# Gated recurrence, four attention layers, feed-forward and expert mixture over four sequences

A Trainium2 kernel in raw Bass, and a series of changes to it. Each change is traced through the code, then its result is given.

The kernel takes four sequences of 512 tokens, one per turn, through a gated recurrence, four attentions (WINDOW, ALIBI, MASKED, CAUSAL), a feed-forward layer and a mixture of eight experts. Each engine has its own instruction stream, and the sync, tensor, scalar and vector streams walk the same list from `steps_of(kind)`: "S" scores, "P" and "M" the split maximum, "T" key-major scores and their exp, "V" the value sums in `bank(3)`, and "N" the normalised heads in `ot`. `project_out` then multiplies `ot` by the output weights into banks 4 and 5, which the vector engine reads through `z(t)`. Counting semaphores order the engines, and `Events.at` and `Events.prior` turn a place in the program into a target count. The expert work of the preceding sequence is slotted between these steps through `fill`, on banks 6 and 7.

## The inputs

The reference program's inputs, by name, type and shape:

~~~text
x: float32 [4, 512, 256]
ctx_1024: float32 [4, 512, 256]
fside_BxSxS2_0: float32 [4, 512, 512]
mask_BxSxS2_ik1: int32 [4, 512, 512]
L0_attn_a_param: float32 [256]
L0_attn_w_in: float32 [8, 32, 32]
L0_attn_w_a: float32 [8, 32, 32]
L0_xattn_in_proj_w: float32 [768, 256]
L0_xattn_in_proj_b: float32 [768]
L0_xattn_out_w: float32 [256, 256]
L0_xattn_out_b: float32 [256]
L0_ffn_W_fc: float32 [1024, 256]
L0_ffn_b_fc: float32 [1024]
L0_ffn_A_fc: float32 [16, 256]
L0_ffn_B_fc: float32 [1024, 16]
L0_ffn_W_proj: float32 [256, 1024]
L0_ffn_b_proj: float32 [256]
L0_ffn_A_proj: float32 [16, 1024]
L0_ffn_B_proj: float32 [256, 16]
L1_attn_in_proj_weight: float32 [768, 256]
L1_attn_in_proj_bias: float32 [768]
L1_attn_out_proj_weight: float32 [256, 256]
L1_attn_out_proj_bias: float32 [256]
L1_xattn_wq_k: float32 [256, 256]
L1_xattn_wq_b: float32 [256]
L1_xattn_wk_k: float32 [256, 256]
L1_xattn_wk_b: float32 [256]
L1_xattn_wv_k: float32 [256, 256]
L1_xattn_wv_b: float32 [256]
L1_xattn_wo_k: float32 [256, 256]
L1_xattn_wo_b: float32 [256]
L1_ffn_g1: float32 [256]
L1_ffn_Wq: float32 [256, 256]
L1_ffn_Wdkv: float32 [256, 128]
L1_ffn_Wuk: float32 [128, 256]
L1_ffn_Wuv: float32 [128, 256]
L1_ffn_Wo: float32 [256, 256]
L1_ffn_g2: float32 [256]
L1_ffn_gate_w: float32 [256, 8]
L1_ffn_w1: float32 [8, 256, 512]
L1_ffn_w2: float32 [8, 512, 256]
~~~

## The kernel

This version passes the check below. Parts that the changes do not touch are left out, as marked.

~~~python
import concourse.bass as bass
from concourse import mybir
from contextlib import ExitStack
F32 = mybir.dt.float32
BF16 = mybir.dt.bfloat16
I32 = mybir.dt.int32
ALU = mybir.AluOpType
ACT = mybir.ActivationFunctionType
AX = mybir.AxisListType
P = 128
NB, S, D = 4, 512, 256
H, HD = 16, 16
NT = S // P
NC = D // P
G, J = 4, 4
F = 1024
NF = F // P
R = 16
LAT = 128
NE, EH = 8, 512
NH = EH // P
BANK = 512
QSCALE = 0.25
LN_EPS, RMS_EPS = 1e-5, 1e-6
LORA_SCALING = 2.0
QMAX = 127.0
ROUND = 1.5 * 2.0 ** 23
NEG = -998244352.0
LOWEST = -3.0e38
RMAX = bass.bass_isa.ReduceOp.max
Q_PARTS = (0, 0, 1, 1, 0, 2)
K_PARTS = (0, 1, 0, 1, 2, 0)
ROWS = len(Q_PARTS) * HD
Q_SLOPE = ROWS
K_SLOPE = ROWS + 3
ALL_ROWS = ROWS + 9
CLAMPED = {h: (0 if h < 7 else 1 if h < 9 else 2, 3 if h % 2 == 0 else 2) for h in range(11)}
CLAMP_AT = {}
# ... lines 39 to 42 left out
CLAMP_COLS = _at
PACK = [
# ... lines 45 to 54 left out
PACK_COLS = _at
QKVO = 3 * NC * D + G * D
CONST = {"ident": 0, "tri_q": P, "tri_k": 2 * P}
CONST_COLS = 3 * P
WINDOW, ALIBI, MASKED, CAUSAL = range(4)
STEPS = {WINDOW: 1, ALIBI: NT, MASKED: NT, CAUSAL: NT}
KINDS = (WINDOW, ALIBI, MASKED, CAUSAL)
QUADS_BEFORE = {WINDOW: 0, ALIBI: G, MASKED: G * 5, CAUSAL: G * 9}
QUADS = G * 13
def corrections(h, q):
    first, n = CLAMPED.get(h, (NT, 0))
    return [(d, CLAMP_AT[h] + m * (S - first * P) + (d - first) * P) for d in range(first, q + 1) for m in range(n)]
def steps_of(kind):
    n, out = STEPS[kind], []
    ahead = [("S", g, s, pair) for g in range(G) for s in range(n) for pair in range(2)]
    waiting = []
    def scores(count):
        for _ in range(min(count, len(ahead))):
            out.append(ahead.pop(0))
            _, g, s, pair = out[-1]
            tick()
            if (s, pair) == (n - 1, 1):
                out.append(("P", g, 0, 0))
                waiting.append([M_AFTER[kind], ("M", g, 0, 0)])
    def tick():
        for entry in waiting:
            entry[0] -= 1
        while waiting and waiting[0][0] <= 0:
            out.append(waiting.pop(0)[1])
    scores(2 * n + LEAD[kind])
    for g in range(G):
        for s in range(n):
            for pair in range(2):
                while waiting and waiting[0][1][1] <= g:
                    out.append(waiting.pop(0)[1])
                out.append(("T", g, s, pair))
                tick()
                scores(1)
            if s > 0:
                out.append(("V", g, s - 1, 0))
            elif g > 0:
                out.append(("V", g - 1, n - 1, 0))
                out.append(("N", g - 1, 0, 0))
    return out + [("V", G - 1, n - 1, 0), ("N", G - 1, 0, 0)]
LEAD = {WINDOW: 2, ALIBI: 4, MASKED: 4, CAUSAL: 4}
M_AFTER = {WINDOW: 1, ALIBI: 2, MASKED: 2, CAUSAL: 2}
EXPERT_WORK = [("up", 0, 0)]
for _e in range(NE):
    EXPERT_WORK += [("up", _e, m) for m in range(1, NH)]
    EXPERT_WORK += [("up", _e + 1, 0)] if _e + 1 < NE else []
    EXPERT_WORK += [("down", _e, m) for m in range(NT // 2)]
ITEMS = len(EXPERT_WORK)
ITEM_AT = {w: k for k, w in enumerate(EXPERT_WORK)}
EH_SLOTS = NH + 1
EXPERT_BANKS = (6, 7)
TAIL_BANKS = (6, 7, 0, 1)
def fill_plan():
    plan, at = {}, 0
    def put(place, n):
        nonlocal at
        n = min(n, ITEMS - at)
        plan[place] = (at, at + n)
        at += n
# ... lines 118 to 133 left out
FILL = {"load": 2, "gates": 2, "norm": 1, "xt": 0, "project": 3,
        "after": {WINDOW: (("V", 0, 0),), ALIBI: (("V", 1, 0), ("V", 3, 0)), MASKED: (("V", 0, 0), ("V", 2, 0)), CAUSAL: (("V", 1, 0),)}}
PLAN, FINAL = fill_plan()
assert FINAL[0] in ("attend", "project") and FINAL[1] == 3, FINAL
CATCH_UP = {"load", FINAL} | {(what, a) for what in ("xt", "project") for a in range(len(KINDS))}
class Events:
    def __init__(self, ctx, nc, name, per_turn, once=0):
        self.sem = ctx.enter_context(nc.semaphore(name))
        self.per_turn, self.once, self.name = per_turn, once, name
    def at(self, turn, count):
        return turn * self.per_turn + (self.once + count)
    def prior(self, turn, count):
        return turn * self.per_turn + (self.once + count - self.per_turn)
class Steps:
    def __init__(self, counted):
        self.counted, self.count, self.turn = counted, 0, None
    def one(self):
        self.count += 1
        return 1
    def so_far(self):
        return self.count if self.turn is None else self.counted.at(self.turn, self.count)
    def begin(self, turn):
        if self.turn is None:
            assert self.count == self.counted.once, (self.counted.name, "once", self.count)
        self.count, self.turn = 0, turn
    def end(self):
        assert self.count == self.counted.per_turn, (self.counted.name, "per turn", self.count)
VECTOR_ONCE, VECTOR_TURN = 25, 177
ACT_ONCE, ACT_TURN = 3, 1
def decoder(nc, ins, out):
    ctx = ExitStack()
    with ctx:
        def sb(name, shape, dt=F32):
            return ctx.enter_context(nc.sbuf_tensor(name, shape, dt))
        def events(name, per_turn, once=0):
            return Events(ctx, nc, name, per_turn, once)
        pack = sb("pack", [P, PACK_COLS])
        const = sb("const", [P, CONST_COLS], BF16)
        x = sb("x", [P, NT, D])
        y = sb("y", [P, NT, D])
        xt = sb("xt", [P, NC, S])
        ct = sb("ct", [P, NC, S])
        qs = sb("qs", [P, H, S], BF16)
        ks = sb("ks", [P, H, S], BF16)
        va = sb("va", [P, NT, H, 32])
        ones = sb("ones", [P, 32])
        ot = sb("ot", [P, G, S])
        big = sb("big", [P, 4 * J * S])
        side = sb("side", [P, max(CLAMP_COLS // 2, 2 * NT * S + NT * S // 2)])
        wa = sb("wa", [P, 2, QKVO])
        w1 = sb("w1", [P, 2, NC, EH])
        w2 = sb("w2", [P, 2, NH, D])
        ht = sb("ht", [P, NC, S])
        eh = sb("eh", [P, EH_SLOTS, S])
        ys = sb("ys", [P, NT, D])
        mx = sb("mx", [P, G, NT, J])
        mr = sb("mr", [P, NT, J])
        mp = sb("mp", [P, G, NT, 3, J], BF16)
# ... lines 192 to 206 left out
        ps = ctx.enter_context(nc.psum_tensor("ps", [P, 8 * BANK], F32))
        def bank(b, n=1):
            return ps[:, b * BANK:(b + n) * BANK]
        def attention_weights(a):
            at, out = wa[:, a % 2, :], []
            for n, c in enumerate((NC, NC, NC, G)):
                out.append(at[:, n * NC * D:(n * NC + c) * D].rearrange("p (c n) -> p c n", c=c))
            return out
        def w(name):
            at, n = PACK_AT[name]
            return pack[:, at:at + n]
        def w3(name, a):
            return w(name).rearrange("p (a n) -> p a n", a=a)
        def part(at, *dims):
            n = 1
            for d in dims:
                n *= d
            v = big[:, at:at + n]
            if len(dims) == 2:
                return v.rearrange("p (a b) -> p a b", a=dims[0])
            return v.rearrange("p (a b c) -> p a b c", a=dims[0], b=dims[1])
# ... lines 228 to 234 left out
            "p (o i c s) -> p o i c s", o=2, i=3, c=NC)
        hid = part(0, NF, S)
        prob = part(0, 4, J, S)
        rank = big[:, 7168:7168 + 2 * NT * NE * NE].rearrange("p (a n) -> p a n", a=2)
        qtmp = big[:, 0:2048]
        lora = big[0:R, 2048:2048 + 2 * (D + F)]
        clamp = side[:, 0:CLAMP_COLS // 2].bitcast(BF16)
        grp = side[:, 0:NT * S].rearrange("p (a s) -> p a s", a=NT)
        neg = side[:, NT * S:2 * NT * S].rearrange("p (a s) -> p a s", a=NT)
        negt = side[:, 2 * NT * S:2 * NT * S + NT * S // 2].bitcast(BF16).rearrange(
            "p (a s) -> p a s", a=NT)
        rinv = xt[:, 0, :]
        recip = y[:, 2:4, :].rearrange("p a n -> p (a n)")
        identf = w("ident")
        identb = const[:, CONST["ident"]:CONST["ident"] + P]
        tri_q = const[:, CONST["tri_q"]:CONST["tri_q"] + P]
        tri_k = const[:, CONST["tri_k"]:CONST["tri_k"] + P]
        s_w = events("weights_loaded", 0, 16)
        s_c = events("constants_loaded", 0, 16 * 5)
        s_set = events("buffers_set", 0, 4)
        s_amax = events("weight_max", 0, 2)
        s_amaxall = events("weight_max_everywhere", 0, 2)
        s_lora = events("lora_product", 0, 4)
        s_loraused = events("lora_used", 0, 4)
        s_sp = events("softplus_exp", 0, 2)
        s_prep = events("weights_prepared", 0, 1)
        s_x = events("inputs_loaded", 16 * 2)
        s_alibi = events("alibi_loaded", 16 * 2)
        s_side = events("group_and_mask_loaded", 16 * 3)
        s_vec = events("vector_steps", VECTOR_TURN, VECTOR_ONCE)
        s_act = events("scalar_steps", ACT_TURN, ACT_ONCE)
        s_gates = events("gates_ready", 1)
# ... lines 267 to 289 left out
        s_op = events("operands_loaded", 16 * 12 * 4)
        s_va = events("values_ready", 4)
        s_s = events("scores_ready", J * QUADS)
        s_max = events("maximum_taken", J * QUADS)
        s_mp = events("maximum_split", 4 * G)
        s_mt = events("maximum_transposed", 4 * G)
        s_mc = events("maximum_copied", 4 * G)
        s_md = events("maximum_in_operand", 16 * 4 * G)
        s_t = events("key_major_ready", J * QUADS)
        s_exp = events("exp_done", J * QUADS)
        s_pg = events("grouped_ready", 2 * G * NT)
        s_pv = events("values_summed", QUADS)
        s_o = events("heads_normalised", 4 * G)
        s_h = events("hidden_ready", NF)
        s_hc = events("hidden_done", NF)
        s_item = events("expert_product", ITEMS)
        s_th = events("expert_tanh", NE * NH)
        s_done = events("expert_item_done", ITEMS)
        s_router = events("router_ready", 1)
        s_dif = events("router_shifted", 1)
        s_rexp = events("router_exp", 1)
        s_w1 = [events(f"expert_up_{i}_loaded", 16 * NE // 2) for i in range(2)]
        s_w2 = [events(f"expert_down_{i}_loaded", 16 * NE // 2) for i in range(2)]
        s_wa = [events(f"attention_weights_{i}_loaded", 16 * 2) for i in range(2)]
        s_ss = events("squares_summed", 2)
        s_out = events("stored", 16)
        def quad(kind, g, s):
            return QUADS_BEFORE[kind] + g * STEPS[kind] + s
        block = ctx.enter_context(nc.Block())
        @block.sync
        def _(sp):
# ... lines 321 to 326 left out
            def weights_up(turn, e):
                sp.dma_start(w1[:, e % 2, :, :], ins["w1"][e]).then_inc(s_w1[e % 2].sem, 16)
            def weights_down(turn, e):
                sp.dma_start(w2[:, e % 2, :, :], ins["w2"][e]).then_inc(s_w2[e % 2].sem, 16)
            def expert_items(turn, first, end):
                for k in range(first, end):
                    what, e, m = EXPERT_WORK[k]
                    if what == "up" and m == NH - 1 and e + 2 < NE:
                        sp.wait_ge(s_item.sem, s_item.prior(turn, k + 1))
                        weights_up(turn, e + 2)
                    if what == "down" and m == NT // 2 - 1 and e + 2 < NE:
                        sp.wait_ge(s_item.sem, s_item.prior(turn, k + 1))
                        weights_down(turn, e + 2)
            def store(turn, place):
                sp.wait_ge(s_final.sem, s_final.prior(turn, NT))
                sp.dma_start(place, ys[:, :, :]).then_inc(s_out.sem, 16)
            def sequence(turn, filled):
                def one(name):
                    return ins[name][bass.ds(turn, 1)].rearrange("a p n m -> (a p) n m")
                def fill(place):
                    if filled:
                        expert_items(turn, *PLAN[place])
                        if place == FINAL:
                            store(turn, o_out)
                def weights(a):
                    sp.dma_start(wa[:, a % 2, :], ins["attention"][a]).then_inc(s_wa[a % 2].sem, 16)
                x_in, c_in = one("x"), one("c")
                if filled:
                    o_out = out[bass.ds(turn - 1, 1)].rearrange("a p n m -> (a p) n m")
                sp.dma_start(xt[:, :, :], x_in).then_inc(s_x.sem, 16)
                sp.dma_start(ct[:, :, :], c_in).then_inc(s_x.sem, 16)
                weights(0)
# ... lines 359 to 364 left out
                for a, kind in enumerate(KINDS):
                    if kind in (ALIBI, MASKED):
                        sp.wait_ge(s_z.sem, s_z.at(turn, NT * 2 * a))
                        weights(a + 1)
                    if kind == ALIBI:
                        sp.wait_ge(s_pv.sem, s_pv.at(turn, QUADS_BEFORE[ALIBI]))
                        sp.dma_start(qs[Q_SLOPE:Q_SLOPE + 3, :, :], ins["q_rows"]).then_inc(s_alibi.sem, 16)
                    if kind == MASKED:
                        sp.wait_ge(s_pv.sem, s_pv.at(turn, QUADS_BEFORE[MASKED]))
                        sp.dma_start(neg.bitcast(I32), m_in).then_inc(s_side.sem, 16)
                        sp.dma_start(grp.bitcast(I32), mt_in).then_inc(s_side.sem, 16)
# ... lines 376 to 379 left out
                            sp.wait_ge(s_p[i].sem, s_p[i].at(turn, 2 * a + o + 1))
                            for slot in range(6):
                                if slots[slot] == i:
                                    sp.dma_start(dst[slot * HD:(slot + 1) * HD, :, :], parts[:, o, i, :, :])\
                                      .then_inc(s_op.sem, 16)
                    at = Q_SLOPE + 6 if kind == ALIBI else ROWS
                    fill(("xt", a))
                    fill(("project", a))
                    for k, (what, g, s, half_) in enumerate(steps_of(kind)):
                        if what == "M":
                            sp.wait_ge(s_mc.sem, s_mc.at(turn, G * a + g + 1))
                            sp.dma_start(qs[at:at + 3, J * g:J * g + J, :], mrow[:, :]).then_inc(s_md.sem, 16)
                        fill(("attend", a, k))
                    fill(("norm", a))
                    if a == 0:
                        fill("ffn_norm")
                    if a == 2:
                        fill("rms")
                sp.wait_ge(s_xt.sem, s_xt.at(turn, 6))
                for e in range(2):
                    weights_up(turn, e)
                    weights_down(turn, e)
            sequence(0, False)
            with sp.Fori(1, NB) as turn:
                sequence(turn, True)
# ... lines 405 to 408 left out
        def _(pe):
            def product(dst, lhs_rhs):
                for i, (lhs, rhs) in enumerate(lhs_rhs):
                    ins_ = pe.matmul(dst, lhs, rhs, start=(i == 0), stop=(i == len(lhs_rhs) - 1))
                return ins_
# ... lines 414 to 446 left out
            def sequence(turn, filled):
                def fill(place):
                    if filled:
                        expert_items(turn, *PLAN[place], EXPERT_BANKS)
# ... lines 451 to 459 left out
                for t in range(NT):
                    for c in range(NC):
                        i = pe.transpose(ps[:, 4 * BANK + t * D + c * P:4 * BANK + t * D + (c + 1) * P],
                                         xt[:, c, t * P:(t + 1) * P], identf)
                    i.then_inc(s_z.sem, 1)
                fill("rg")
                def to_feature_major(n, norm, src):
                    for t in range(NT):
                        pe.wait_ge(s_norm.sem, s_norm.at(turn, NT * norm + t + 1))
                        for c in range(NC):
                            i = pe.transpose(ps[:, (2 + c) * BANK + t * P:(2 + c) * BANK + (t + 1) * P],
                                             src[:, t, c * P:(c + 1) * P], identf)
                    i.then_inc(s_xtp.sem, 1)
                    pe.wait_ge(s_xt.sem, s_xt.at(turn, n + 1))
# ... lines 474 to 486 left out
                def attend(a, kind):
# ... lines 488 to 493 left out
                    for k, (what, g, s, pair) in enumerate(steps_of(kind)):
# ... lines 495 to 551 left out
                                        width = S - d * P
                                        col = CLAMP_AT[h] + p * width
                                        i = pe.matmul(dst[:, (d + s) * P:S], identb, clamp[:, col:col + S - (d + s) * P],
                                                      start=False, stop=(m == len(fixed) - 1))
                                i.then_inc(s_t.sem, 1)
                                key += 1
                        elif what == "V":
                            q_ = quad(kind, g, s)
                            pe.wait_ge(s_exp.sem, s_exp.at(turn, J * (q_ + 1)))
                            if kind == MASKED:
                                pe.wait_ge(s_pg.sem, s_pg.at(turn, 2 * (NT * g + s + 1)))
                            if s == 0 and (a or g):
                                pe.wait_ge(s_o.sem, s_o.at(turn, G * a + g))
                            slot = q_ % 2 if kind == MASKED else q_ % 3
                            first, last = s == 0, s == STEPS[kind] - 1
                            if kind == WINDOW:
                                for q in range(NT):
                                    t = slice(q * P, (q + 1) * P)
                                    for n in range(J):
                                        i = pe.matmul(bank(3)[32 * n:32 * n + 32, t], va[:, q, J * g + n, :],
                                                      prob[:, slot, n, t], start=True, stop=True, tile_position=(0, 32 * n))
                            elif kind == MASKED:
                                for n in range(J):
                                    pe.matmul(bank(3)[32 * n:32 * n + 32, :], ones[:, :], prob[:, slot, n, :],
                                              start=first, stop=False, tile_position=(0, 32 * n), skip_group_check=True)
                                for n in range(J):
                                    i = pe.matmul(bank(3)[32 * n:32 * n + 16, :], va[:, s, J * g + n, 0:HD],
                                                  prob[:, 2 + slot, n, :], start=False, stop=last,
                                                  tile_position=(0, 32 * n), skip_group_check=True)
                            else:
                                lo = s * P if kind == CAUSAL else 0
                                for n in range(J):
                                    i = pe.matmul(bank(3)[32 * n:32 * n + 32, lo:S], va[:, s, J * g + n, :],
                                                  prob[:, slot, n, lo:S], start=first, stop=last, tile_position=(0, 32 * n))
                            i.then_inc(s_pv.sem, 1)
                    fill(("attend", a, k))
                def project_out(a):
                    wo = attention_weights(a)[3]
                    pe.wait_ge(s_o.sem, s_o.at(turn, G * (a + 1)))
                    for t in range(NT):
                        i = product(ps[:, 4 * BANK + t * D:4 * BANK + (t + 1) * D],
                                    [(ot[:, g, t * P:(t + 1) * P], wo[:, g, :]) for g in range(G)])
                        i.then_inc(s_z.sem, 1)
                    fill(("norm", a))
                to_feature_major(0, 0, x)
                fill(("xt", 0))
                project(0, xt, ct)
                fill(("project", 0))
                attend(0, WINDOW)
                project_out(0)
                to_feature_major(1, 1, x)
                fc, proj = w3("fc", NC), w3("proj", NF)
                for m in range(NF):
                    if m >= 4:
                        pe.wait_ge(s_hc.sem, s_hc.at(turn, m - 3))
# ... lines 607 to 609 left out
                for t in range(NT):
                    i = product(ps[:, 4 * BANK + t * D:4 * BANK + (t + 1) * D],
                                [(hid[:, m, t * P:(t + 1) * P], proj[:, m, :]) for m in range(NF)])
                    i.then_inc(s_z.sem, 1)
                fill("ffn_norm")
                to_feature_major(2, 2, x)
# ... lines 616 to 628 left out
                to_feature_major(4, 5, y)
                product(bank(0), [(w3("m_lat", NC)[:, n, :], xt[:, n, :]) for n in range(NC)]).then_inc(s_lat.sem, 1)
                pe.wait_ge(s_latc.sem, s_latc.at(turn, 1))
                lat = ct[:, 0:1, :]
# ... lines 633 to 647 left out
        def _(act):
# ... lines 649 to 651 left out
            act.wait_ge(s_act.sem, step.so_far())
            act.activation(small[:, 4:6], small[:, 2:4], ACT.Copy, bias=1.0).then_inc(s_act.sem, step.one())
            act.wait_ge(s_act.sem, step.so_far())
            act.activation(small[:, 6:8], small[:, 4:6], ACT.Ln).then_inc(s_act.sem, step.one())
            act.wait_ge(s_prep.sem, 1)
            def expert_items(turn, first, end, ring):
                for k in range(first, end):
                    what, e, m = EXPERT_WORK[k]
                    if what == "up":
                        act.wait_ge(s_item.sem, s_item.prior(turn, k + 1))
                        act.activation(eh[:, (NH * e + m) % EH_SLOTS, :], bank(ring[k % len(ring)]), ACT.Tanh, scale=0.5)\
                           .then_inc(s_th.sem, 1)
            def sequence(turn, filled):
                step.begin(turn)
                def fill(place):
                    if filled:
                        expert_items(turn, *PLAN[place], EXPERT_BANKS)
# ... lines 669 to 681 left out
                fill("rg")
                def copy_xt(n, dst=xt):
                    act.wait_ge(s_xtp.sem, s_xtp.at(turn, n + 1))
                    act.activation(dst[:, :, :].rearrange("p c s -> p (c s)"), bank(2, 2), ACT.Copy).then_inc(s_xt.sem, 1)
                def squares():
                    for t in range(NT):
                        i = act.activation(big[:, 6144 + t * D:6144 + (t + 1) * D], x[:, t, :], ACT.Square, accum_out=ve[:, t:t + 1])
                    return i
                def split(a, qb, kb):
                    for o, (b, scale) in enumerate(((qb, QSCALE), (kb, 1.0))):
                        act.wait_ge(s_proj.sem, s_proj.at(turn, 3 * a + o + 1))
                        for c in range(NC):
                            bias = b[:, c:c + 1] if b is not None else 0.0
                            i = act.activation(parts[:, o, 0, c, :], bank(2 * o + c), ACT.Identity, bias=bias, scale=scale)
                        i.then_inc(s_p[0].sem, 1)
                        for c in range(NC):
                            bias = b[:, c:c + 1] if b is not None else 0.0
                            i = act.activation(qk[:, o, c, :], bank(2 * o + c), ACT.Identity, bias=bias, scale=scale)
                        i.then_inc(s_f.sem, 1)
                def attend(a, kind):
                    key = J * QUADS_BEFORE[kind]
                    for k, (what, g, s, pair) in enumerate(steps_of(kind)):
                        if k:
                            fill(("attend", a, k - 1))
                        if what == "M":
                            act.wait_ge(s_mt.sem, s_mt.at(turn, G * a + g + 1))
                            if a or g:
                                act.wait_ge(s_md.sem, s_md.at(turn, 16 * (G * a + g)))
                            act.activation(mrow[:, :], bank(2)[0:3 * J, :].bitcast(BF16)[:, 0:S], ACT.Copy)\
                               .then_inc(s_mc.sem, 1)
                        elif what == "T":
                            q_ = quad(kind, g, s)
                            ring = 2 if kind == MASKED else 3
                            slot = q_ % ring
                            if pair == 0 and q_ - ring >= QUADS_BEFORE[kind]:
                                act.wait_ge(s_pv.sem, s_pv.at(turn, q_ - ring + 1))
                            lo = s * P if kind == CAUSAL else 0
                            for n in (2 * pair, 2 * pair + 1):
                                act.wait_ge(s_t.sem, s_t.at(turn, key + 1))
                                act.activation(prob[:, slot, n, lo:S], bank(4 + key % 2)[:, lo:S], ACT.Exp)\
                                   .then_inc(s_exp.sem, 1)
                                key += 1
                    fill(("attend", a, k))
# ... lines 725 to 751 left out
                act.wait_ge(s_lat.sem, s_lat.at(turn, 1))
                act.activation(ct[:, 0, :], bank(0), ACT.Copy).then_inc(s_latc.sem, 1)
                fill(("xt", 3))
                split(3, None, None)
# ... lines 756 to 769 left out
        def _(pool):
            pool.memset(va[:, :, :, :].rearrange("p t h n -> p (t h n)"), 1.0).then_inc(s_set.sem, 1)
            pool.memset(ones[:, 0:HD], 0.0).then_inc(s_set.sem, 1)
            pool.memset(ones[:, HD:32], 1.0).then_inc(s_set.sem, 1)
            pool.memset(small[:, 14:15], 0.25).then_inc(s_set.sem, 1)
            for n in range(2):
                pool.wait_ge(s_amax.sem, n + 1)
# ... lines 777 to 779 left out
            def final_inverse_root(turn):
                pool.wait_ge(s_fvar.sem, s_fvar.prior(turn, 1))
                pool.tensor_tensor(frstd[:, :], fve[:, :], half[:, :], ALU.pow).then_inc(s_frstd.sem, 1)
            def sequence(turn, filled):
                def inverse_root(n):
                    pool.wait_ge(s_var.sem, s_var.at(turn, n + 1))
                    pool.tensor_tensor(rstd[:, :], ve[:, :], half[:, :], ALU.pow).then_inc(s_rstd.sem, 1)
                def add_bias(n, name):
                    pool.wait_ge(s_xtp.sem, s_xtp.at(turn, n + 1))
                    pool.tensor_tensor(x[:, :, :], x[:, :, :], w(name).rearrange("p (a n) -> p a n", a=1)
                                       .to_broadcast([P, NT, D]), ALU.add).then_inc(s_bias.sem, 1)
# ... lines 791 to 803 left out
        def _(dve):
            step = Steps(s_vec)
            dve.wait_ge(s_w.sem, 16)
            dve.wait_ge(s_set.sem, 4)
            ap = w("a_param")
            dve.tensor_scalar(small[:, 0:2], ap, -1.0, None, ALU.mult).then_inc(s_vec.sem, step.one())
            dve.wait_ge(s_vec.sem, step.so_far())
            dve.tensor_tensor(small[:, 0:2], small[:, 0:2], ap, ALU.max).then_inc(s_sp.sem, 1)
            for name, at in (("l0_qb", 8), ("l1_qb", 10), ("x_qb", 16)):
                dve.tensor_scalar(small[:, at:at + 2], w(name), QSCALE, None, ALU.mult).then_inc(s_vec.sem, step.one())
            for n, name in enumerate(("fc", "proj")):
                dve.tensor_reduce(small[:, 18 + n:19 + n], w(name), AX.X, ALU.max, apply_absolute_value=True)\
                   .then_inc(s_amax.sem, 1)
            scale, inv = small[:, 20:22], small[:, 22:24]
            dve.wait_ge(s_amaxall.sem, 2)
            dve.tensor_scalar(scale, scale, 1.0 / QMAX, None, ALU.mult).then_inc(s_vec.sem, step.one())
            dve.wait_ge(s_vec.sem, step.so_far())
            dve.reciprocal(inv, scale).then_inc(s_vec.sem, step.one())
            dve.wait_ge(s_vec.sem, step.so_far())
            for n, name in enumerate(("fc", "proj")):
                wt = w(name)
                dve.tensor_scalar(qtmp, wt, inv[:, n:n + 1], ROUND, ALU.mult, ALU.add).then_inc(s_vec.sem, step.one())
                dve.wait_ge(s_vec.sem, step.so_far())
                dve.tensor_scalar(qtmp, qtmp, -ROUND, QMAX, ALU.add, ALU.min).then_inc(s_vec.sem, step.one())
# ... lines 828 to 852 left out
            def carry():
                dve.memset(spare[:, len(carried):len(carried) + 1], 0.0)
                carried.append(0)
# ... lines 856 to 884 left out
            def sequence(turn, filled):
# ... lines 886 to 888 left out
                def fill(place):
                    if not filled:
                        return
                    first, end = PLAN[place]
                    while todo and todo[0] < (end if place in CATCH_UP else first):
                        expert_item(turn, todo.pop(0), EXPERT_BANKS)
                    if place == FINAL:
                        final_norm(turn)
                fill("load")
                def z(t):
                    return ps[:, 4 * BANK + t * D:4 * BANK + (t + 1) * D]
                dve.wait_ge(s_decay.sem, s_decay.at(turn, 1))
                dve.tensor_tensor(stp, dec, dec, ALU.mult).then_inc(s_vec.sem, step.one())
                dve.wait_ge(s_vec.sem, step.so_far())
                dve.tensor_scalar(stp, stp, 1.0, None, ALU.min).then_inc(s_sq.sem, 1)
                dve.scalar_tensor_tensor(gx, tg[:, 0, :, :], 1.0, xt[:, :, :], ALU.add, ALU.mult).then_inc(s_vec.sem, step.one())
                dve.wait_ge(s_vec.sem, step.so_far())
                dve.wait_ge(s_mult.sem, s_mult.at(turn, 1))
                dve.tensor_tensor(gx, gx, stp, ALU.mult).then_inc(s_vec.sem, step.one())
                dve.wait_ge(s_vec.sem, step.so_far())
                for c in range(NC):
                    dve.tensor_tensor_scan(st[:, c, :], dec[:, c, :], gx[:, c, :], 0.0, ALU.mult, ALU.add).then_inc(s_vec.sem, step.one())
                dve.wait_ge(s_vec.sem, step.so_far())
                dve.tensor_tensor(xt[:, :, :], xt[:, :, :], st, ALU.add).then_inc(s_rg.sem, 1)
                fill("gates")
                def moments(n, src):
# ... lines 915 to 923 left out
                    for t in range(NT):
                        dve.tensor_scalar(x[:, t, :], src(t), mv[:, t, 0:1], rstd[:, t:t + 1],
                                          ALU.subtract, ALU.mult).then_inc(s_norm.sem, 1)
                def layer_norm(n, zi):
                    for t in range(NT):
                        if t % 2 == 0:
                            dve.wait_ge(s_z.sem, s_z.at(turn, NT * zi + t + 2))
                        if zi and t == 0:
                            dve.wait_ge(s_bias.sem, s_bias.at(turn, zi))
                        if zi:
                            dve.tensor_tensor(y[:, t, :], z(t), x[:, t, :], ALU.add).then_inc(s_vec.sem, step.one())
                    if zi:
                        dve.wait_ge(s_vec.sem, step.so_far())
                    moments(n, (lambda t: y[:, t, :]) if zi else z)
                def rms_norm(n, k, gain):
                    dve.wait_ge(s_ss.sem, s_ss.at(turn, k + 1))
                    dve.tensor_scalar(ve[:, :], ve[:, :], 1.0 / D, RMS_EPS, ALU.mult, ALU.add).then_inc(s_var.sem, 1)
                    dve.wait_ge(s_rstd.sem, s_rstd.at(turn, n + 1))
                    for t in range(NT):
                        dve.scalar_tensor_tensor(y[:, t, :], x[:, t, :], rstd[:, t:t + 1], w(gain), ALU.mult, ALU.mult)\
                           .then_inc(s_norm.sem, 1)
# ... lines 945 to 964 left out
                def attend(a, kind):
                    score = J * QUADS_BEFORE[kind]
                    for k, (what, g, s, pair) in enumerate(steps_of(kind)):
# ... lines 968 to 985 left out
                        elif what == "P":
                            m, p3 = mx[:, g, :, :], mp[:, g, :, :, :]
                            dve.wait_ge(s_max.sem, s_max.at(turn, J * (QUADS_BEFORE[kind] + (g + 1) * STEPS[kind])))
                            dve.tensor_scalar(p3[:, :, 0, :], m, -1.0, None, ALU.mult).then_inc(s_vec.sem, step.one())
                            dve.wait_ge(s_vec.sem, step.so_far())
                            dve.scalar_tensor_tensor(mr[:, :, :], m, -1.0, p3[:, :, 0, :], ALU.mult, ALU.subtract).then_inc(s_vec.sem, step.one())
                            dve.wait_ge(s_vec.sem, step.so_far())
                            dve.tensor_copy(p3[:, :, 1, :], mr[:, :, :]).then_inc(s_vec.sem, step.one())
                            dve.wait_ge(s_vec.sem, step.so_far())
                            dve.tensor_tensor(p3[:, :, 2, :], mr[:, :, :], p3[:, :, 1, :], ALU.subtract).then_inc(s_mp.sem, 1)
                        elif what == "T":
                            if kind == MASKED:
                                q_ = quad(kind, g, s)
                                slot = q_ % 2
                                dve.wait_ge(s_exp.sem, s_exp.at(turn, J * q_ + 2 * pair + 2))
                                if pair == 0 and q_ - 2 >= QUADS_BEFORE[kind]:
                                    dve.wait_ge(s_pv.sem, s_pv.at(turn, q_ - 1))
                                if NT * g + s + pair == 0:
                                    dve.wait_ge(s_side.sem, s_side.at(turn, 16 * 3))
                                for n in (2 * pair, 2 * pair + 1):
                                    i = dve.tensor_tensor(prob[:, 2 + slot, n, :], prob[:, slot, n, :], grp[:, s, :], ALU.mult)
                                i.then_inc(s_pg.sem, 1)
                        elif what == "N":
                            dve.wait_ge(s_pv.sem, s_pv.at(turn, quad(kind, g, STEPS[kind] - 1) + 1))
                            dve.reciprocal(recip, bank(3)).then_inc(s_vec.sem, step.one())
                            dve.wait_ge(s_vec.sem, step.so_far())
                            carry()
                            dve.stream_shuffle(rinv, recip, [HD] * 32).then_inc(s_vec.sem, step.one())
                            dve.wait_ge(s_vec.sem, step.so_far())
                            dve.tensor_tensor(ot[:, g, :], bank(3), rinv, ALU.mult).then_inc(s_o.sem, 1)
                    fill(("attend", a, k))
                layer_norm(0, 0)
                fill("rg")
                fill(("xt", 0))
                split(0, "l0_vb")
                fill(("project", 0))
                attend(0, WINDOW)
                layer_norm(1, 1)
                fill(("norm", 0))
                layer_norm(2, 2)
                fill("ffn_norm")
                fill(("xt", 1))
# ... lines 1028 to 1032 left out
                dve.wait_ge(s_side.sem, s_side.at(turn, 16 * 2))
                dve.tensor_scalar(neg, neg.bitcast(I32), -NEG, NEG, ALU.mult, ALU.add).then_inc(s_vec.sem, step.one())
                dve.tensor_scalar(negt, grp.bitcast(I32), -NEG, NEG, ALU.mult, ALU.add).then_inc(s_negt.sem, 1)
                dve.wait_ge(s_vec.sem, step.so_far())
                fill(("xt", 2))
# ... lines 1038 to 1050 left out
                for t in range(NT):
                    if t % 2 == 0:
                        dve.wait_ge(s_z.sem, s_z.at(turn, NT * 5 + t + 2))
                    dve.scalar_tensor_tensor(ys[:, t, :], x[:, t, :], 2.0, z(t), ALU.mult, ALU.add).then_inc(s_vec.sem, step.one())
                dve.wait_ge(s_vec.sem, step.so_far())
                for t in range(NT):
# ... lines 1057 to 1079 left out
                for t in range(NT):
                    r1 = rank[:, 1, t * NE * NE:(t + 1) * NE * NE]
                    dve.tensor_tensor(r1, r1, w("before"), ALU.mult).then_inc(s_vec.sem, step.one())
                dve.wait_ge(s_vec.sem, step.so_far())
                dve.tensor_tensor(rank[:, 0, :], rank[:, 0, :], rank[:, 1, :], ALU.add).then_inc(s_vec.sem, step.one())
# ... lines 1085 to 1087 left out
                dve.wait_ge(s_rexp.sem, s_rexp.at(turn, 1))
                dve.scalar_tensor_tensor(lr, lr, 2.0, le, ALU.is_lt, ALU.mult).then_inc(s_vec.sem, step.one())
                dve.wait_ge(s_vec.sem, step.so_far())
                dve.tensor_reduce(gat[:, 1, :], lr.rearrange(te, t=NT), AX.X, ALU.add).then_inc(s_vec.sem, step.one())
                dve.wait_ge(s_vec.sem, step.so_far())
                dve.reciprocal(gat[:, 2, :], gat[:, 1, :]).then_inc(s_vec.sem, step.one())
                dve.wait_ge(s_vec.sem, step.so_far())
                for t in range(NT):
                    dve.tensor_scalar(comb[:, t, :], lr[:, t * NE:(t + 1) * NE], gat[:, 2, t:t + 1], 0.5, ALU.mult, ALU.mult).then_inc(s_vec.sem, step.one())
                dve.wait_ge(s_vec.sem, step.so_far())
                assert not filled or not todo
# ... lines 1099 to 1106 left out
def by_heads(np, v):
    a = v.reshape(v.shape[:-1] + (H // NC, NC, HD))
    return np.ascontiguousarray(np.moveaxis(a, (-3, -2, -1), (-1, -3, -2))).reshape(v.shape)
def lay_out(np, i):
    def rows(m):
        return np.ascontiguousarray(m.reshape(m.shape[0] // P, P, -1).transpose(1, 0, 2)).reshape(P, -1)
    def padded(m):
        out = np.zeros((G, J, 32, D), np.float32)
        out[:, :, 0:HD] = m.reshape(G, J, HD, D)
        return np.ascontiguousarray(out.reshape(G, P, D).transpose(1, 0, 2)).reshape(P, G * D)
    def column(v):
        return np.ascontiguousarray(v.reshape(-1, P).T)
    def everywhere(v):
        return np.broadcast_to(v.reshape(1, -1), (P, v.size))
    def diagonal(m):
        out = np.zeros((NC, P, P), np.float32)
        for h in range(8):
            c, at = h // 4, 32 * (h % 4)
            out[c, at:at + 32, at:at + 32] = m[h]
        return np.ascontiguousarray(out.transpose(1, 0, 2)).reshape(P, NC * P)
# ... lines 1127 to 1154 left out
    def tiles(a):
        return np.ascontiguousarray(a.reshape(NB, a.shape[1] // P, P, a.shape[2]).transpose(0, 2, 1, 3))
# ... lines 1157 to 1167 left out
    def in_parts(v):
        out = []
        for _ in range(3):
            out.append(v.astype(bf16))
            v = (v - out[-1].astype(np.float32)).astype(np.float32)
        return out
# ... lines 1174 to 1188 left out
def kernel(**inputs):
# ... lines 1190 to 1194 left out
    ins = {name: nc.dram_tensor(f"in_{name}", a.shape, mybir.dt.from_np(a.dtype), kind="ExternalInput").ap()
           for name, a in arrays.items()}
    out = nc.dram_tensor("out", (NB, P, NT, D), F32, kind="ExternalOutput").ap()
# ... lines 1198 to 1202 left out
~~~

## The check

Each version is built for the chip and then run in the instruction-level simulator with its race detector on. The run must end, and the outputs must be finite and agree with the reference within bounds. A version can fail by a data race (a PSUM bank conflict among them), a semaphore race, a deadlock, NaN or inf, wrong values, a read of memory that it has not written, or a refusal by the build. The simulator fills memory that was never written with NaN and refuses most reads of bytes that still belong to an earlier tile.

## Change 1, to the kernel above

~~~diff
--- before.py
+++ after.py
@@ -587,11 +587,14 @@
                     fill(("attend", a, k))
                 def project_out(a):
                     wo = attention_weights(a)[3]
-                    pe.wait_ge(s_o.sem, s_o.at(turn, G * (a + 1)))
-                    for t in range(NT):
-                        i = product(ps[:, 4 * BANK + t * D:4 * BANK + (t + 1) * D],
-                                    [(ot[:, g, t * P:(t + 1) * P], wo[:, g, :]) for g in range(G)])
-                        i.then_inc(s_z.sem, 1)
+                    for groups in (range(G - 1), (G - 1,)):
+                        pe.wait_ge(s_o.sem, s_o.at(turn, G * a + groups[-1] + 1))
+                        for t in range(NT):
+                            for g in groups:
+                                i = pe.matmul(ps[:, 4 * BANK + t * D:4 * BANK + (t + 1) * D], ot[:, g, t * P:(t + 1) * P],
+                                              wo[:, g, :], start=(g == 0 and t % 2 == 0), stop=(g == G - 1), skip_group_check=True)
+                            if g == G - 1:
+                                i.then_inc(s_z.sem, 1)
                     fill(("norm", a))
                 to_feature_major(0, 0, x)
                 fill(("xt", 0))
~~~

The change splits `project_out` into a pass over the first `G - 1` head groups and a pass over the last, each behind its own `s_o` wait, with `start` set only for `g == 0` on even `t`. Two things are to be checked: whether the exp reads of banks 4 and 5 are finished before the first pass writes them, and whether each `t` keeps its partial sum until the second pass.

`attend` on the tensor engine issues its whole list before `project_out`, and the last "V" there is ("V", G - 1, n - 1, 0). That step executes `pe.wait_ge(s_exp.sem, s_exp.at(turn, J * (q_ + 1)))` with `q_` the kind's last quad, so every `ACT.Exp` read of `bank(4 + key % 2)` has completed before the engine moves on. The first pass waits only for `s_o` at `G * a + 3`, which covers `ot` groups 0 to 2, yet the exp reads are already behind it.

Each `t` fills 256 fp32 columns, so t = 0 and 1 share bank 4, and t = 2 and 3 share bank 5. The Trainium skill's page "PSUM — Partial Sum Buffer" states that a starting matmul clears the written-bits of the whole bank on the quadrants it writes. Thus t = 0 clears both halves, t = 1 finds clear bits and overwrites, and groups 1 and 2 add; t = 2 does this for bank 5. The second pass never starts, so g = 3 adds to four intact sums. In `project_out`, `s_z` rises only there, once per `t`.

Verdict: it passes the check.

Result: the version passed the check.

## Change 2, to the kernel above

~~~diff
--- before.py
+++ after.py
@@ -79,24 +79,37 @@
     def tick():
         for entry in waiting:
             entry[0] -= 1
-        while waiting and waiting[0][0] <= 0:
-            out.append(waiting.pop(0)[1])
+        take(lambda count, entry: count <= 0)
+    def take(due):
+        for late in [w for w in waiting if due(*w)]:
+            waiting.remove(late)
+            out.append(late[1])
+    def way_out(g):
+        out.append(("C", g, 0, 0))
+        waiting.append([R_AFTER[kind], ("R", g, 0, 0)])
+        waiting.append([N_AFTER[kind], ("N", g, 0, 0)])
     scores(2 * n + LEAD[kind])
     for g in range(G):
         for s in range(n):
             for pair in range(2):
-                while waiting and waiting[0][1][1] <= g:
-                    out.append(waiting.pop(0)[1])
+                take(lambda count, entry: entry[:2] == ("M", g))
                 out.append(("T", g, s, pair))
                 tick()
                 scores(1)
             if s > 0:
                 out.append(("V", g, s - 1, 0))
             elif g > 0:
+                take(lambda count, entry: entry[1] < g - 1)
                 out.append(("V", g - 1, n - 1, 0))
-                out.append(("N", g - 1, 0, 0))
-    return out + [("V", G - 1, n - 1, 0), ("N", G - 1, 0, 0)]
+                way_out(g - 1)
+    take(lambda count, entry: True)
+    out.append(("V", G - 1, n - 1, 0))
+    way_out(G - 1)
+    take(lambda count, entry: True)
+    return out
 LEAD = {WINDOW: 2, ALIBI: 4, MASKED: 4, CAUSAL: 4}
+R_AFTER = {WINDOW: 2, ALIBI: 4, MASKED: 3, CAUSAL: 4}
+N_AFTER = {WINDOW: 4, ALIBI: 8, MASKED: 6, CAUSAL: 8}
 M_AFTER = {WINDOW: 1, ALIBI: 2, MASKED: 2, CAUSAL: 2}
 EXPERT_WORK = [("up", 0, 0)]
 for _e in range(NE):
@@ -158,7 +171,7 @@
         self.count, self.turn = 0, turn
     def end(self):
         assert self.count == self.counted.per_turn, (self.counted.name, "per turn", self.count)
-VECTOR_ONCE, VECTOR_TURN = 25, 177
+VECTOR_ONCE, VECTOR_TURN = 25, 161
 ACT_ONCE, ACT_TURN = 3, 1
 def decoder(nc, ins, out):
     ctx = ExitStack()
@@ -176,6 +189,7 @@
         qs = sb("qs", [P, H, S], BF16)
         ks = sb("ks", [P, H, S], BF16)
         va = sb("va", [P, NT, H, 32])
+        sums = sb("sums", [P, J * S // P])
         ones = sb("ones", [P, 32])
         ot = sb("ot", [P, G, S])
         big = sb("big", [P, 4 * J * S])
@@ -244,7 +258,8 @@
         negt = side[:, 2 * NT * S:2 * NT * S + NT * S // 2].bitcast(BF16).rearrange(
             "p (a s) -> p a s", a=NT)
         rinv = xt[:, 0, :]
-        recip = y[:, 2:4, :].rearrange("p a n -> p (a n)")
+        sum_rows = ot[HD:P:32, :, :]
+        recip_rows = xt[HD:P:32, 1, :]
         identf = w("ident")
         identb = const[:, CONST["ident"]:CONST["ident"] + P]
         tri_q = const[:, CONST["tri_q"]:CONST["tri_q"] + P]
@@ -299,6 +314,10 @@
         s_exp = events("exp_done", J * QUADS)
         s_pg = events("grouped_ready", 2 * G * NT)
         s_pv = events("values_summed", QUADS)
+        s_oc = events("heads_copied", 4 * G)
+        s_sum_in = events("sums_spread", 16 * 4 * G)
+        s_rc = events("reciprocals_ready", 4 * G)
+        s_rc_in = events("reciprocals_in_rows", 16 * 4 * G)
         s_o = events("heads_normalised", 4 * G)
         s_h = events("hidden_ready", NF)
         s_hc = events("hidden_done", NF)
@@ -389,6 +408,12 @@
                         if what == "M":
                             sp.wait_ge(s_mc.sem, s_mc.at(turn, G * a + g + 1))
                             sp.dma_start(qs[at:at + 3, J * g:J * g + J, :], mrow[:, :]).then_inc(s_md.sem, 16)
+                        if what == "C":
+                            sp.wait_ge(s_oc.sem, s_oc.at(turn, G * a + g + 1))
+                            sp.dma_start(sums[:, :], sum_rows[:, g, :]).then_inc(s_sum_in.sem, 16)
+                        if what == "R":
+                            sp.wait_ge(s_rc.sem, s_rc.at(turn, G * a + g + 1))
+                            sp.dma_start(recip_rows, sums[:, :]).then_inc(s_rc_in.sem, 16)
                         fill(("attend", a, k))
                     fill(("norm", a))
                     if a == 0:
@@ -561,7 +586,7 @@
                             if kind == MASKED:
                                 pe.wait_ge(s_pg.sem, s_pg.at(turn, 2 * (NT * g + s + 1)))
                             if s == 0 and (a or g):
-                                pe.wait_ge(s_o.sem, s_o.at(turn, G * a + g))
+                                pe.wait_ge(s_oc.sem, s_oc.at(turn, G * a + g))
                             slot = q_ % 2 if kind == MASKED else q_ % 3
                             first, last = s == 0, s == STEPS[kind] - 1
                             if kind == WINDOW:
@@ -709,6 +734,9 @@
                                 act.wait_ge(s_md.sem, s_md.at(turn, 16 * (G * a + g)))
                             act.activation(mrow[:, :], bank(2)[0:3 * J, :].bitcast(BF16)[:, 0:S], ACT.Copy)\
                                .then_inc(s_mc.sem, 1)
+                        elif what == "C":
+                            act.wait_ge(s_pv.sem, s_pv.at(turn, quad(kind, g, STEPS[kind] - 1) + 1))
+                            act.activation(ot[:, g, :], bank(3), ACT.Copy).then_inc(s_oc.sem, 1)
                         elif what == "T":
                             q_ = quad(kind, g, s)
                             ring = 2 if kind == MASKED else 3
@@ -1005,14 +1033,15 @@
                                 for n in (2 * pair, 2 * pair + 1):
                                     i = dve.tensor_tensor(prob[:, 2 + slot, n, :], prob[:, slot, n, :], grp[:, s, :], ALU.mult)
                                 i.then_inc(s_pg.sem, 1)
+                        elif what == "R":
+                            dve.wait_ge(s_sum_in.sem, s_sum_in.at(turn, 16 * (G * a + g + 1)))
+                            dve.reciprocal(sums[:, :], sums[:, :]).then_inc(s_rc.sem, 1)
                         elif what == "N":
-                            dve.wait_ge(s_pv.sem, s_pv.at(turn, quad(kind, g, STEPS[kind] - 1) + 1))
-                            dve.reciprocal(recip, bank(3)).then_inc(s_vec.sem, step.one())
+                            dve.wait_ge(s_rc_in.sem, s_rc_in.at(turn, 16 * (G * a + g + 1)))
+                            carry()
+                            dve.stream_shuffle(rinv, xt[:, 1, :], [HD] * 32).then_inc(s_vec.sem, step.one())
                             dve.wait_ge(s_vec.sem, step.so_far())
-                            carry()
-                            dve.stream_shuffle(rinv, recip, [HD] * 32).then_inc(s_vec.sem, step.one())
-                            dve.wait_ge(s_vec.sem, step.so_far())
-                            dve.tensor_tensor(ot[:, g, :], bank(3), rinv, ALU.mult).then_inc(s_o.sem, 1)
+                            dve.tensor_tensor(ot[:, g, :], ot[:, g, :], rinv, ALU.mult).then_inc(s_o.sem, 1)
                     fill(("attend", a, k))
                 layer_norm(0, 0)
                 fill("rg")
~~~

The change copies `bank(3)` into `ot` on the scalar engine, sends the sum rows by DMA through `sums` for the reciprocal, and normalises `ot` in place in later steps. Two things are to be checked: whether `sums` is refilled only after the DMA into `recip_rows` has read it, and whether the order from `steps_of` lets every engine's waits be met.

`sp` issues both copies that touch `sums`: the fill at "C" and `sp.dma_start(recip_rows, sums[:, :])` at "R". Each pairs 4 rows of 512 with 128 partitions of 16. By the Trainium skill's page "DMA: Bandwidth & Descriptors" both run on the same four engines of `sp`'s rings, where descriptors are consumed in order and a later one completes only after an earlier one has finished reading. "C" of group g + 1 stands behind "R" and "N" of g, because `take(lambda count, entry: entry[1] < g - 1)`, or `take(lambda count, entry: True)` ahead of the last group's "V", empties older groups first. The refill is queued behind that read.

The sync, tensor, scalar and vector engines walk one list. "C" needs the "V" just before it; `s_oc` at `G * a + g` is "C" of g - 1, emitted ahead of V(g, 0). "R" needs the copy of "C". "N" needs the copy of "R", which enters `waiting` first with the smaller count (2 against 4, 4 against 8, 3 against 6). "M" of g is taken before T(g). Each of these waits names an earlier entry or an upstream engine in the same one, so none closes a circle. Sixteen "N" steps lose one `s_vec` step each: 177 - 16 = 161.

Verdict: it passes the check.

Result: the version passed the check.

## Change 3, on top of change 2

~~~diff
--- before.py
+++ after.py
@@ -612,11 +612,14 @@
                     fill(("attend", a, k))
                 def project_out(a):
                     wo = attention_weights(a)[3]
-                    pe.wait_ge(s_o.sem, s_o.at(turn, G * (a + 1)))
-                    for t in range(NT):
-                        i = product(ps[:, 4 * BANK + t * D:4 * BANK + (t + 1) * D],
-                                    [(ot[:, g, t * P:(t + 1) * P], wo[:, g, :]) for g in range(G)])
-                        i.then_inc(s_z.sem, 1)
+                    for groups in (range(G - 1), (G - 1,)):
+                        pe.wait_ge(s_o.sem, s_o.at(turn, G * a + groups[-1] + 1))
+                        for t in range(NT):
+                            for g in groups:
+                                i = pe.matmul(ps[:, 4 * BANK + t * D:4 * BANK + (t + 1) * D], ot[:, g, t * P:(t + 1) * P],
+                                              wo[:, g, :], start=(g == 0), stop=(g == G - 1), skip_group_check=True)
+                            if g == G - 1:
+                                i.then_inc(s_z.sem, 1)
                     fill(("norm", a))
                 to_feature_major(0, 0, x)
                 fill(("xt", 0))
~~~

The change splits `project_out` into a pass over the first `G - 1` groups and a pass over the last, with `start` set on every `t`'s `g == 0` matmul. Two things are to be checked: whether the first `s_o` wait covers the in-place normalising of the `ot` groups read, and whether each `t`'s written-bits stay set until its `G - 1` matmul.

`dve.tensor_tensor(ot[:, g, :], ot[:, g, :], rinv, ALU.mult).then_inc(s_o.sem, 1)` raises `s_o` once per group. `steps_of` puts "N" of group g ahead of "C" of g + 1, so the groups finish in order. The first wait, `G * a + 3`, therefore means that groups 0, 1 and 2 are normalised in place, and the second, `G * a + 4`, adds group 3. Each pass reads finished `ot` data.

Each `t` owns 256 of the 512 fp32 columns of a bank: t = 0 and 1 lie in bank 4, t = 2 and 3 in bank 5. After t = 0 has summed three groups, t = 1 issues g = 0 with `start=(g == 0)`, and a starting matmul clears the written-bits of its whole bank on all four quadrants it writes. The sum of t = 0 stays as data with clear bits. In the second pass its g = 3 matmul has no `start` and overwrites that sum instead of adding. The start of t = 3 costs t = 2 its sum in the same way. `s_z` still counts four, so `layer_norm` takes token tiles 0 and 2 with only the last group's heads.

Verdict: it gives wrong values.

Result: the version gave wrong values.

~~~text
output 0 (4, 512, 256): relative error 9.659e-01 (under 2e-2 is asked for); farthest at (1, 124, 2): -3.514575719833374 for 1.5321192741394043
~~~

## Change 4, on top of change 2

~~~diff
--- before.py
+++ after.py
@@ -612,11 +612,14 @@
                     fill(("attend", a, k))
                 def project_out(a):
                     wo = attention_weights(a)[3]
-                    pe.wait_ge(s_o.sem, s_o.at(turn, G * (a + 1)))
-                    for t in range(NT):
-                        i = product(ps[:, 4 * BANK + t * D:4 * BANK + (t + 1) * D],
-                                    [(ot[:, g, t * P:(t + 1) * P], wo[:, g, :]) for g in range(G)])
-                        i.then_inc(s_z.sem, 1)
+                    for groups in (range(G - 1), (G - 1,)):
+                        pe.wait_ge(s_o.sem, s_o.at(turn, G * a + groups[-1] + 1))
+                        for t in range(NT):
+                            for g in groups:
+                                i = pe.matmul(ps[:, 4 * BANK + t * D:4 * BANK + (t + 1) * D], ot[:, g, t * P:(t + 1) * P],
+                                              wo[:, g, :], start=(g == 0 and t % 2 == 0), stop=(g == G - 1), skip_group_check=True)
+                            if g == G - 1:
+                                i.then_inc(s_z.sem, 1)
                     fill(("norm", a))
                 to_feature_major(0, 0, x)
                 fill(("xt", 0))
~~~

The change splits `project_out` into a pass over the first `G - 1` groups and a pass over the last, with `start` set only for `g == 0` on even `t`. Two things are to be checked: whether an odd `t`'s first matmul overwrites what its half bank held, and whether each pass's `s_o` wait covers the in-place normalising of the `ot` groups it reads.

t = 0 and t = 1 are the halves of bank 4, t = 2 and t = 3 those of bank 5, and the exps of "T" read both banks earlier. The last "V" on the tensor engine waited for all of them through `s_exp`. A matmul with `start` clears the written-bits of the whole bank on the quadrants it writes, here all 128 partitions. At t = 0, g = 0, this clears both halves. The g = 0 matmul of t = 1 has no `start`, finds clear bits and overwrites the old scores; g = 1 and 2 add. Bank 5 follows with t = 2 and 3. No later matmul of `project_out` starts, so g = 3 adds to every `t`.

`s_o` rises once per "N", and "N" of g precedes "C" of g + 1 in the list, so the counts come in group order. `G * a + 3` covers the in-place products of groups 0 to 2, and `G * a + 4` that of group 3. While the first pass reads those three groups, "C" and "N" of group 3 touch no part of `ot` but `ot[:, 3, :]`. They need the last "V", already issued, and nothing from `project_out`, so the second wait is met.

Verdict: it passes the check.

Result: the version passed the check.

## Change 5, on top of change 2

~~~diff
--- before.py
+++ after.py
@@ -586,7 +586,7 @@
                             if kind == MASKED:
                                 pe.wait_ge(s_pg.sem, s_pg.at(turn, 2 * (NT * g + s + 1)))
                             if s == 0 and (a or g):
-                                pe.wait_ge(s_oc.sem, s_oc.at(turn, G * a + g))
+                                pe.wait_ge(s_o.sem, s_o.at(turn, G * a + g))
                             slot = q_ % 2 if kind == MASKED else q_ % 3
                             first, last = s == 0, s == STEPS[kind] - 1
                             if kind == WINDOW:
~~~

The change makes the first "V" step of a group wait on `s_o`, the normalised heads, in place of `s_oc`, the copied heads. Two things are to be checked: whether the vector engine can reach "N" of group `g - 1` without scores that the tensor engine issues after that "V", and whether the `s_o` count implies that the copy out of `bank(3)` has finished.

In ALIBI `n` is 4 and scores run 12 ahead, so each "T" up to the twentieth is followed by one score. "C" of group 0 comes after T(1, 0, 1), with "R" set to 4 ticks and "N" to 8. T(1, 1, 0), T(1, 1, 1) and their two scores spend 4 ticks: "R" of group 0 is emitted, then V(1, 0), with 4 ticks left on "N". The list goes on T(1, 2, 0), S(3, 0, 0), "M" of group 2, T(1, 2, 1), S(3, 0, 1), and only then "N" of group 0.

With a = 1 and g = 1, V(1, 0) waits for `s_o` at 5, which is that "N". The vector engine must first take the maxima of S(3, 0, 0) and S(3, 0, 1), and the tensor engine issues those scores behind the waiting "V". `act` stops at T(1, 2, 0) wanting `s_t` at 41, and `sp` at "M" of group 2 wanting `s_mc` at 7. The circle is closed.

The count would imply the copy out of `bank(3)`, since "N" follows `s_rc_in`, `s_rc`, `s_sum_in` and `s_oc`; here it never arrives.

Verdict: it deadlocks.

Result: the version deadlocked.

~~~text
DeadlockException: Deadlock detected!
simulate(): machine quiescent with 40 timeline(s) still parked — deadlock:
  core 0 I-136: parked on SemWait { wait: SyncWait { sync_type: semaphore, id: 146, ant_name: Some("maximum_copied"), wait_mode: sem_ge_imm, wait_value: Some(7), wait_reg: None }, receive_overhead_ns: 0 }
  core 0 I-1520: parked on DeviceAcquire { device: Engine { engine: PE, component: WAIT_STAGE }, role: OTHER, parts: DeviceParts { mask: 65535, mode: 0 } }
  core 0 I-1520: parked on SemWait { wait: SyncWait { sync_type: semaphore, id: 156, ant_name: Some("heads_normalised"), wait_mode: sem_ge_imm, wait_value: Some(5), wait_reg: None }, receive_overhead_ns: 29 }
  core 0 I-1521: parked on DeviceAcquire { device: Engine { engine: PE, component: WAIT_STAGE }, role: OTHER, parts: DeviceParts { mask: 65535, mode: 0 } }
[cut]
~~~

## Change 6, on top of change 4

~~~diff
--- before.py
+++ after.py
@@ -92,7 +92,8 @@
     for g in range(G):
         for s in range(n):
             for pair in range(2):
-                take(lambda count, entry: entry[:2] == ("M", g))
+                while waiting and waiting[0][1][1] <= g:
+                    out.append(waiting.pop(0)[1])
                 out.append(("T", g, s, pair))
                 tick()
                 scores(1)
@@ -586,7 +587,7 @@
                             if kind == MASKED:
                                 pe.wait_ge(s_pg.sem, s_pg.at(turn, 2 * (NT * g + s + 1)))
                             if s == 0 and (a or g):
-                                pe.wait_ge(s_oc.sem, s_oc.at(turn, G * a + g))
+                                pe.wait_ge(s_o.sem, s_o.at(turn, G * a + g))
                             slot = q_ % 2 if kind == MASKED else q_ % 3
                             first, last = s == 0, s == STEPS[kind] - 1
                             if kind == WINDOW:
~~~

The change drains `waiting` from its head before each "T" while the head's group is at most `g`, and makes a group's first "V" wait on `s_o` in place of `s_oc`. Two things are to be checked: whether every "M" of group `g` is still emitted before that group's first "T", and whether "N" of group `g - 1` always precedes the first "V" of group `g`.

"M" entries join `waiting` in group order, and "R" and "N" entries carry groups below the current `g`. Ahead of "M" of group g there can stand only an "M" of a lower group or an "R" or "N" of g - 1 or lower. All of these meet `waiting[0][1][1] <= g` and are popped, so "M" of g leaves before T(g, 0, 0).

For the kinds with `n` = 4, "C" of g - 1 follows "T" number 10, 18 or 26. "M" of groups 1 to 3 joins after number 4, 12 and 20 and leaves two ticks later, so `waiting` holds just "R" and "N". Both are popped before T(g, 1, 0), and V(g, 0) follows T(g, 1, 1). In WINDOW "M" of group 3 heads the list at "C" of group 0; the tick of T(2, 0, 0) emits it, and "R" and "N" of group 0 go before T(2, 0, 1), ahead of V(1, 0). Group 1's go before T(3, 0, 0), group 2's in the last `take` before V(3, 0).

So `s_o` at `G * a + g` is always earlier in the list. It also implies `s_oc`, since "N" follows "R" and the copies from "C".

Verdict: it passes the check.

Result: the version passed the check.
